# Pacing of the token scatters on the GpSimd queue in a two-layer routed FFN kernel

A Trainium2 kernel in raw Bass, reviewed for correctness before it was run.

## The reference

~~~python
import numpy as np
import jax
import jax.numpy as jnp
def _softmax(x, axis=-1):
    return jax.nn.softmax(x, axis=axis)
def _gelu(x):
    return jax.nn.gelu(x, approximate=True)
def _silu(x):
    return jax.nn.silu(x)
def _sigmoid(x):
    return jax.nn.sigmoid(x)
def _layernorm(x, axis=-1, eps=1e-05):
    m = jnp.mean(x, axis=axis, keepdims=True)
    v = jnp.var(x, axis=axis, keepdims=True)
    return (x - m) / jnp.sqrt(v + eps)
def _scatter_add(tgt, idx, src, axis=0):
    return tgt.at[idx].add(src)
def _segment_sum(src, seg, n):
    return jax.ops.segment_sum(src, seg, n)
kernel_name = 'mk_adaln_ffn_d2_seqx_r8_8a9123'
def setup_inputs(seed: int=0):
    np.random.seed(seed)
    _w = jnp.asarray
    def _rec_inputs():
        import jax
        import jax.numpy as jnp
        _rk = jax.random.key(seed)
        x = -7.109e-05 + 0.9999 * jax.random.normal(jax.random.fold_in(_rk, 1), (128, 32, 256), jnp.float32)
        _lenS = 32 - jax.random.randint(jax.random.fold_in(_rk, 7), (128,), 0, max(1, 32 // 4) + 1, jnp.int32)
        _lenS2 = 32 - jax.random.randint(jax.random.fold_in(_rk, 8), (128,), 0, max(1, 32 // 4) + 1, jnp.int32)
        itok_B_0_6 = jax.random.randint(jax.random.fold_in(_rk, 11), (128,), 0, 7, jnp.int32)
        itok_B_1_198 = jax.random.randint(jax.random.fold_in(_rk, 12), (128,), 1, 199, jnp.int32)
        return (x, itok_B_0_6, itok_B_1_198)
    x, itok_B_0_6, itok_B_1_198 = _rec_inputs()
    def _L0_cond_setup():
        import jax, jax.numpy as jnp
        import numpy as np
        B, T, D_IN, D_OUT = (16, 256, 256, 256)
        N_ADAPTERS, RANK = (8, 16)
        key = jax.random.key(seed)
        k_x, k_w, k_a, k_b, k_s, k_idx = jax.random.split(key, 6)
        x = jax.random.normal(k_x, (B, T, D_IN), dtype=jnp.float32)
        W = jax.random.normal(k_w, (D_OUT, D_IN), dtype=jnp.float32) * (1.0 / np.sqrt(D_IN))
        A = jax.random.normal(k_a, (N_ADAPTERS, RANK, D_IN), dtype=jnp.float32) * 0.02
        Bm = jax.random.normal(k_b, (N_ADAPTERS, D_OUT, RANK), dtype=jnp.float32) * 0.02
        scalings = jnp.ones((N_ADAPTERS,), dtype=jnp.float32)
        adapter_idx = jax.random.randint(k_idx, (B,), 0, N_ADAPTERS, dtype=jnp.int32)
        return {'x': x, 'W': W, 'A': A, 'Bm': Bm, 'scalings': scalings, 'adapter_idx': adapter_idx}
    _L0_cond_all = _L0_cond_setup()
    _L0_cond_in = {k: v for k, v in _L0_cond_all.items() if k in ('W', 'A', 'Bm', 'scalings')}
    del _L0_cond_all
    def _L0_ffn_setup():
        import jax, jax.numpy as jnp
        import numpy as np
        TOP_K = 2
        NUM_EXPERTS = 8
        ROUTE_SCALE = 1.0
        key = jax.random.key(seed)
        ks = jax.random.split(key, 8)
        bs, slen, dim, hidden, E = (4, 128, 256, 128, NUM_EXPERTS)
        s = 0.02
        return {'x': jax.random.normal(ks[0], (bs, slen, dim), jnp.float32), 'gate_w': jax.random.normal(ks[1], (E, dim), jnp.float32) * s, 'w1': jax.random.normal(ks[2], (E, hidden, dim), jnp.float32) * s, 'w2': jax.random.normal(ks[3], (E, dim, hidden), jnp.float32) * s, 'w3': jax.random.normal(ks[4], (E, hidden, dim), jnp.float32) * s, 'ws1': jax.random.normal(ks[5], (hidden, dim), jnp.float32) * s, 'ws2': jax.random.normal(ks[6], (dim, hidden), jnp.float32) * s, 'ws3': jax.random.normal(ks[7], (hidden, dim), jnp.float32) * s}
    _L0_ffn_all = _L0_ffn_setup()
    _L0_ffn_in = {k: v for k, v in _L0_ffn_all.items() if k in ('gate_w', 'w1', 'w2', 'w3', 'ws1', 'ws2', 'ws3')}
    del _L0_ffn_all
    def _L1_cond_setup():
        import jax, jax.numpy as jnp
        import numpy as np
        B, C, T = (128, 32, 256)
        S, D = (200, 32)
        key = jax.random.key(seed)
        k1, k2, k3 = jax.random.split(key, 3)
        x = jax.random.normal(k1, (B, C, T), dtype=jnp.float32)
        conditions = jax.random.randint(k2, (B,), 0, S, dtype=jnp.int64)
        weights = jax.random.normal(k3, (S, C, D), dtype=jnp.float32) / jnp.sqrt(jnp.float32(C))
        return {'x': x, 'conditions': conditions, 'weights': weights}
    _L1_cond_all = _L1_cond_setup()
    _L1_cond_in = {k: v for k, v in _L1_cond_all.items() if k in ('weights',)}
    del _L1_cond_all
    def _L1_ffn_setup():
        import jax, jax.numpy as jnp
        import numpy as np
        ACT_BITS = 8
        HIDDEN = 256
        INTERMEDIATE = 512
        EPS = 1e-05
        def fwht(x):
            shape = x.shape
            n = shape[-1]
            x = x.reshape(-1, n)
            h = 1
            while h < n:
                x = x.reshape(-1, n // (2 * h), 2, h)
                a, b = (x[:, :, 0, :], x[:, :, 1, :])
                x = jnp.stack((a + b, a - b), axis=2).reshape(-1, n)
                h *= 2
            return (x * (1.0 / np.sqrt(n))).reshape(shape)
        def _ste(x, q):
            return x + jax.lax.stop_gradient(q - x)
        def act_quant(x, bits):
            qb = float(2 ** (bits - 1) - 1)
            scale = qb / jnp.clip(jnp.max(jnp.abs(x), axis=-1, keepdims=True), EPS, None)
            q = jnp.clip(jnp.round(x * scale), -qb, qb) / scale
            return _ste(x, q)
        def weight_quant(w):
            scale = jnp.clip(jnp.mean(jnp.abs(w)), EPS, None)
            q = jnp.clip(jnp.round(w / scale), -1.0, 1.0) * scale
            return _ste(w, q)
        def hbitlinear(x, w, bits):
            xq = act_quant(fwht(x), bits)
            wq = weight_quant(w)
            return jnp.einsum('bsd,fd->bsf', xq, wq)
        key = jax.random.key(seed)
        k1, k2, k3 = jax.random.split(key, 3)
        hidden_states = jax.random.normal(k1, (4, 512, HIDDEN), dtype=jnp.float32)
        w_up = jax.random.normal(k2, (INTERMEDIATE, HIDDEN), dtype=jnp.float32) * 0.02
        w_down = jax.random.normal(k3, (HIDDEN, INTERMEDIATE), dtype=jnp.float32) * 0.02
        return {'hidden_states': hidden_states, 'w_up': w_up, 'w_down': w_down}
    _L1_ffn_all = _L1_ffn_setup()
    _L1_ffn_in = {k: v for k, v in _L1_ffn_all.items() if k in ('w_up', 'w_down')}
    del _L1_ffn_all
    return {'x': x, 'itok_B_0_6': itok_B_0_6, 'itok_B_1_198': itok_B_1_198, 'L0_cond_W': _L0_cond_in['W'], 'L0_cond_A': _L0_cond_in['A'], 'L0_cond_Bm': _L0_cond_in['Bm'], 'L0_cond_scalings': _L0_cond_in['scalings'], 'L0_ffn_gate_w': _L0_ffn_in['gate_w'], 'L0_ffn_w1': _L0_ffn_in['w1'], 'L0_ffn_w2': _L0_ffn_in['w2'], 'L0_ffn_w3': _L0_ffn_in['w3'], 'L0_ffn_ws1': _L0_ffn_in['ws1'], 'L0_ffn_ws2': _L0_ffn_in['ws2'], 'L0_ffn_ws3': _L0_ffn_in['ws3'], 'L1_cond_weights': _L1_cond_in['weights'], 'L1_ffn_w_up': _L1_ffn_in['w_up'], 'L1_ffn_w_down': _L1_ffn_in['w_down']}
def reference(x, itok_B_0_6, itok_B_1_198, L0_cond_W, L0_cond_A, L0_cond_Bm, L0_cond_scalings, L0_ffn_gate_w, L0_ffn_w1, L0_ffn_w2, L0_ffn_w3, L0_ffn_ws1, L0_ffn_ws2, L0_ffn_ws3, L1_cond_weights, L1_ffn_w_up, L1_ffn_w_down):
    import jax
    import jax.numpy as jnp
    def _L0_cond_ref(x, W, A, Bm, scalings, adapter_idx):
        import jax, jax.numpy as jnp
        import numpy as np
        B, T, D_IN, D_OUT = (16, 256, 256, 256)
        N_ADAPTERS, RANK = (8, 16)
        H = jnp.einsum('btd,od->bto', x, W)
        A_b = A[adapter_idx]
        B_b = Bm[adapter_idx]
        s_b = scalings[adapter_idx]
        xa = jnp.einsum('btd,brd->btr', x, A_b)
        delta = jnp.einsum('btr,bor->bto', xa, B_b)
        delta = jax.lax.stop_gradient(delta * s_b[:, None, None])
        return H + delta
    def _L0_ffn_ref(x, gate_w, w1, w2, w3, ws1, ws2, ws3):
        import jax, jax.numpy as jnp
        import numpy as np
        TOP_K = 2
        NUM_EXPERTS = 8
        ROUTE_SCALE = 1.0
        bs, slen, dim = x.shape
        xf = x.reshape(-1, dim)
        logits = (xf @ gate_w.T).astype(jnp.float32)
        scores = jax.nn.sigmoid(logits)
        top_scores, sel_idx = jax.lax.top_k(scores, TOP_K)
        top_scores = top_scores * ROUTE_SCALE
        routed = jnp.zeros_like(xf)
        for k in range(TOP_K):
            xs = xf * top_scores[:, k][:, None]
            h1 = jnp.einsum('td,ehd->teh', xs, w1)
            h3 = jnp.einsum('td,ehd->teh', xs, w3)
            h = jax.nn.silu(h1) * h3
            onehot = jax.nn.one_hot(sel_idx[:, k], NUM_EXPERTS, dtype=h.dtype)
            routed = routed + jnp.einsum('teh,te,edh->td', h, onehot, w2)
        shared = jax.nn.silu(xf @ ws1.T) * (xf @ ws3.T) @ ws2.T
        out = (shared + routed).reshape(bs, slen, dim)
        return out
    def _L1_cond_ref(x, conditions, weights):
        import jax, jax.numpy as jnp
        import numpy as np
        B, C, T = (128, 32, 256)
        S, D = (200, 32)
        w = weights[conditions]
        return jnp.einsum('bct,bcd->bdt', x, w)
    def _L1_ffn_ref(hidden_states, w_up, w_down):
        import jax, jax.numpy as jnp
        import numpy as np
        ACT_BITS = 8
        HIDDEN = 256
        INTERMEDIATE = 512
        EPS = 1e-05
        def fwht(x):
            shape = x.shape
            n = shape[-1]
            x = x.reshape(-1, n)
            h = 1
            while h < n:
                x = x.reshape(-1, n // (2 * h), 2, h)
                a, b = (x[:, :, 0, :], x[:, :, 1, :])
                x = jnp.stack((a + b, a - b), axis=2).reshape(-1, n)
                h *= 2
            return (x * (1.0 / np.sqrt(n))).reshape(shape)
        def _ste(x, q):
            return x + jax.lax.stop_gradient(q - x)
        def act_quant(x, bits):
            qb = float(2 ** (bits - 1) - 1)
            scale = qb / jnp.clip(jnp.max(jnp.abs(x), axis=-1, keepdims=True), EPS, None)
            q = jnp.clip(jnp.round(x * scale), -qb, qb) / scale
            return _ste(x, q)
        def weight_quant(w):
            scale = jnp.clip(jnp.mean(jnp.abs(w)), EPS, None)
            q = jnp.clip(jnp.round(w / scale), -1.0, 1.0) * scale
            return _ste(w, q)
        def hbitlinear(x, w, bits):
            xq = act_quant(fwht(x), bits)
            wq = weight_quant(w)
            return jnp.einsum('bsd,fd->bsf', xq, wq)
        h = hbitlinear(hidden_states, w_up, ACT_BITS)
        h = jnp.square(jax.nn.relu(h))
        return hbitlinear(h, w_down, ACT_BITS)
    x = x + _L0_ffn_ref(_L0_cond_ref(x, L0_cond_W, L0_cond_A, L0_cond_Bm, L0_cond_scalings, itok_B_0_6), L0_ffn_gate_w, L0_ffn_w1, L0_ffn_w2, L0_ffn_w3, L0_ffn_ws1, L0_ffn_ws2, L0_ffn_ws3)
    x = x + _L1_ffn_ref(_L1_cond_ref(x, itok_B_1_198, L1_cond_weights), L1_ffn_w_up, L1_ffn_w_down)
    return x
_drawn_inputs = setup_inputs
def setup_inputs(seed=0):
    import zlib
    import numpy as np
    out = dict(_drawn_inputs(seed))
    spreads = {'L0_cond_scalings': (1.0, 0.2)}
    factors = {}
    for name, (base, spread) in spreads.items():
        noise = np.random.default_rng([zlib.crc32(name.encode()), seed]).standard_normal(out[name].shape)
        drawn = base * np.exp(spread * noise) if base else spread * noise
        out[name] = jnp.asarray(drawn.astype(out[name].dtype))
    for name, factor in factors.items():
        out[name] = (out[name] * factor).astype(out[name].dtype)
    return out
~~~

## The kernel before

This version passed the check below.

Parts that the change does not touch are left out, as marked.

~~~python
from contextlib import ExitStack
import concourse.bass as bass
from concourse import mybir
F32 = mybir.dt.float32
F32R = mybir.dt.float32r
BF16 = mybir.dt.bfloat16
I32 = mybir.dt.int32
I8 = mybir.dt.int8
ALU = mybir.AluOpType
ACT = mybir.ActivationFunctionType
AX = mybir.AxisListType
P = 128
NT = 4096
TB = 512
NBLK = NT // TB
TPS = 16
PHASES = ((4, 25), (8, 46))
GROUP_SIZES = (2, 2, 2, 2)
SEGMENTS = (4, 8)
NPH = len(PHASES)
PARTS = len(SEGMENTS)
BIGGEST = max(SEGMENTS[0], SEGMENTS[1] - SEGMENTS[0])
ENDS = [b for b, _ in PHASES]
NE = 8
STILES = 47
TILES = [n for _, n in PHASES]
PAIRS = [(n + 1) // 2 for n in TILES]
FIRST_PAIR = [sum(PAIRS[:p]) for p in range(NPH + 1)]
ALL_PAIRS = sum(PAIRS)
TILES_OF = [min(2, n - 2 * i) for n in TILES for i in range((n + 1) // 2)]
CARRIED = [(8 * _e - sum(TILES[:-1]) + NE) // 2 for _e in SEGMENTS]
CARRIED[-1] = PAIRS[-1]
NSH = 2 * NBLK
NST = NSH + ALL_PAIRS
D = 256
HID = 512
MAGIC = 12582912.0
EPS = 1e-5
SAT = 17.4
QB = 127.0
C_G, C_R = 1024, 1808
PITCH = D + NE
C_W, C_A, C_B, C_S = 0, 2 * PITCH, 3 * PITCH, 4 * PITCH
C_V = C_S + 768
C_E = C_V + 256
EW = 768
C_END = C_E + NE * EW
TIME = {
# ... lines 49 to 270 left out
        232.2205, 239.5742, 254.1097, 257.0577, 282.6368, 291.6484, 296.7767, 302.4125, 312.4405, 321.1583, 325.9356,
        329.1962, 337.5412, 338.4131, 341.2762, 342.1917],
    "finish_scale": [
        217.8572, 237.6014, 250.0512, 255.9835, 276.7865, 281.3289, 288.7139, 303.4955, 308.4895, 314.4045, 318.1695,
        318.3045, 338.7657, 338.9007, 339.0357, 339.1707],
    "finish": [
        233.3044, 240.7987, 255.1935, 258.1415, 287.3184, 296.9003, 297.8605, 304.8460, 313.6145, 322.2421, 327.0781,
        334.6882, 339.3057, 340.0957, 342.3601, 343.2756],
    "store": [
        234.5126, 244.0571, 256.1055, 259.0535, 290.3241, 297.8123, 298.7725, 305.7580, 314.5265, 323.1541, 327.9901,
        335.6002, 340.2177, 341.0077, 343.2721, 344.1876],
    "y_half": [
        198.7819, 208.2533, 217.0427, 228.0976, 243.8971, 250.7087, 261.7494, 263.0443, 268.7704, 277.6395, 285.8839,
        288.4819, 301.7640, 305.5238, 314.6550, 318.6193],
    "y_fly": [
        199.2029, 199.5414, 208.6898, 209.0283, 217.5187, 217.9922, 228.5186, 228.8571, 244.3627, 244.7012, 251.1297,
        251.4682, 262.4725, 262.8110, 263.4653, 263.8038, 269.3425, 271.1025, 278.1370, 278.4755, 286.6414, 286.9799,
        289.1189, 289.4574, 302.8185, 303.1570, 308.1510, 308.6245, 315.0760, 315.4145, 319.0403, 319.3788],
    "stage2": [
        209.8063, 210.4163, 219.9932, 220.6032, 235.7749, 236.3849, 243.1472, 243.7572, 261.2570, 261.8670, 268.1270,
        268.7370, 274.5415, 275.1515, 278.8139, 279.6939, 286.0314, 288.1084, 294.0698, 296.2948, 299.9880, 300.5980,
        305.6360, 306.5160, 319.9873, 320.5973, 325.8626, 326.4726, 329.3536, 329.9636, 333.4727, 334.0827],
}
SET = [0, 1, 0, 1, 0, 1, 2, 3, 0, 1, 2, 3, 0, 1, 2, 3]
PAIRS_AFTER = (0, 0, 0, 0, 0, 4, 9, 0)
STEPS = []
for _b in range(NBLK):
    STEPS += [(True, 2 * _b), (True, 2 * _b + 1)]
    _n = sum(PAIRS_AFTER[:_b])
    STEPS += [(False, _n + _j) for _j in range(PAIRS_AFTER[_b] if _b < NBLK - 1 else ALL_PAIRS - _n)]
PLACE = {v: _i for _i, v in enumerate(STEPS)}
NX = 4
GROUPS = [(sum(GROUP_SIZES[:_i]), _n) for _i, _n in enumerate(GROUP_SIZES)]
NG = len(GROUPS)
GROUPS_OF = {_f + _n: _i + 1 for _i, (_f, _n) in enumerate(GROUPS)}
LAST_GROUP = [GROUPS_OF[_e] for _e in ENDS]
FED = sorted([(_t + 2.2, "a") for _t in TIME["s_up"] + TIME["up"]] + [(_t + 0.8, "h0w") for _t in TIME["h0w"]])
LEAD = 1.5
def products_by(t):
    done = [n for end, n in FED if end <= t - LEAD]
    return (done[-1], done.count(done[-1])) if done else None
RING = 4
CAP = NT + P
WORD = 8
RAW = 5
XLATE = 4
WORDS = [(n + WORD - 1) // WORD for n in TILES]
W_MAX = max(WORDS)
WARM = 16
def adapter_moe_quant_ffn(nc, xT, x, adapter, cond, WA, WE, scal, cw, wuT, wdT, consts, consts16, out):
    with ExitStack() as ctx:
        def sb(name, shape, dt=F32):
            return ctx.enter_context(nc.sbuf_tensor(name, shape, dt))
        def pb(name):
            return ctx.enter_context(nc.psum_tensor(name, [P, 512], F32))
        def sem(name):
            return ctx.enter_context(nc.semaphore(name))
        gd = nc.dram_tensor("gd", (P, 1024), F32, kind="Internal").ap()
        hs = nc.dram_tensor("hs", (NE * CAP, PITCH), F32, kind="Internal").ap()
        ys = [nc.dram_tensor(f"ys{i}", (n * P, D), F32, kind="Internal").ap()
              for i, n in enumerate((TILES[0] + 2 * CARRIED[0], TILES[1]))]
        WH = sb("WH", [P, C_END], F32R)
        WL = sb("WL", [P, C_END], F32R)
        X1 = sb("X1", [P, 4 * NBLK, D])
        CON = sb("CON", [P, 313])
        IDENT, HADF = CON[:, 0:128], CON[:, 128:256]
        W8, EIDX, SLOT0 = CON[:, 256:264], CON[:, 264:265], CON[:, 265:265 + STILES]
        TILE0 = CON[:, 265:265 + WORD * W_MAX]
        OCTAL = sb("OCTAL", [P, W_MAX, WORD])
        C16 = sb("C16", [P, 3, P], BF16)
        LOWER, ONES16, IDB = C16[:, 0, :], C16[:, 1, :], C16[:, 2, :]
        ONES = sb("ONES", [P, P])
        IDXC = sb("IDXC", [P, 1], I32)
        SCAL = sb("SCAL", [P, 1])
        MASK = sb("MASK", [P, P])
        GS = sb("GS", [P, 11, P])
        XR1 = sb("XR1", [P, 2, TB])
        G4 = sb("G4", [P, 4, 16])
        MCB = sb("MCB", [P, P], BF16)
        SM = sb("SM", [P, 8, NE])
        PB = sb("PB", [P, PARTS + 1, 4, 2 * NE])
        LEN = sb("LEN", [P, PARTS + 1, NE])
        FILLED = sb("FILLED", [P, PARTS, NE + 1])
        START = sb("START", [P, PARTS + 1, NE])
        LINE = sb("LINE", [P, PARTS + 1, NE + 1])
        JUMP = sb("JUMP", [P, PARTS + 1, NE])
        OVER = sb("OVER", [P, max(WORD * W_MAX, 8 * BIGGEST) * NE])
        POSF = sb("POSF", [P, 2, 4 * NBLK])
        POS = sb("POS", [P, 2, 4 * NBLK], I32)
        BASE = sb("BASE", [P, NG + 1, NE])
        TAIL = sb("TAIL", [P, NE], I32)
        ZERO = sb("ZERO", [P, PITCH])
        SCOL = sb("SCOL", [P, 3, 2])
        EXF = sb("EXF", [P, 3 + PARTS, WORD * W_MAX])
        EX = sb("EX", [P, NPH, W_MAX], I32)
        ROWF = sb("ROWF", [P, 2 + PARTS, WORD * W_MAX])
        ROW = sb("ROW", [P, NPH, WORD * W_MAX], I32)
        POSY = sb("POSY", [P, 2, 4 * NBLK], I32)
        EDGE = sb("EDGE", [P, NE, 2])
        MOVE = sb("MOVE", [P, 1 + 2 * NE])
        STEP = sb("STEP", [P, 2 * NE])
        SUMS = sb("SUMS", [P, 2, 4 * BIGGEST])
        WU = sb("WU", [P, 2, HID], BF16)
        WD = sb("WD", [P, 4, D], BF16)
        SW = sb("SW", [P, 9])
        XIN = sb("XIN", [P, NX, 2, PITCH])
        YS = sb("YS", [P, 2, 2, D])
        XSH = sb("XSH", [P, 2, 2, 2 * P], F32R)
        XSL = sb("XSL", [P, 2, 2, 2 * P], F32R)
        T = sb("T", [P, 3, 2 * P])
        HH = sb("HH", [P, 3, 2 * P], F32R)
        HL = sb("HL", [P, 3, 2 * P], F32R)
        XFLAT = XIN[:, :, :, :].rearrange("p a b d -> p (a b d)")
        GATH = XFLAT[:, 2 * HID:4 * HID]
        WUR = XFLAT[:, 0:2 * HID].rearrange("p (k n) -> p k n", k=2)
        WDR = YS[:, :, :, :].rearrange("p a b d -> p (a b) d")
        RAWE = X1[:, 4 * XLATE:, :].rearrange("p t d -> p (t d)")[:, 0:RAW * EW].rearrange("p (e n) -> p e n", e=RAW)
        ZR = sb("ZR", [P, 6144], F32R)
        ZF = sb("ZF", [P, 6656])
        def zr(a, n):
            return ZR[:, a:a + n]
        def zf(a, n):
            return ZF[:, a:a + n]
        XH = zr(0, 2048).rearrange("p (a k t) -> p a k t", a=2, k=2)
        XL = zr(2048, 2048).rearrange("p (a k t) -> p a k t", a=2, k=2)
        XAH = zr(4096, 1024).rearrange("p (a t) -> p a t", a=2)
        XAL = zr(5120, 1024).rearrange("p (a t) -> p a t", a=2)
        HT = zf(0, 4 * RING * PITCH).rearrange("p (t d) -> p t d", d=PITCH)
        FOLDW = zf(4 * RING * PITCH, 512).rearrange("p (o d) -> p o d", o=2)
        FOLDB = zf(4 * RING * PITCH + 512, 256).rearrange("p (o d) -> p o d", o=2)
        RAWA, RAWB = zf(0, C_G), zf(C_G, C_R - C_G)
        XR = zf(5120, 1024).rearrange("p (k t) -> p k t", k=2)
        XR = [XR, XR1[:, :, :]]
        XA = zf(6144, 512)
        IDXI = XA[:, 0:P].bitcast(I32)
        def cut(v, c):
            return v.rearrange("p (c t) -> p c t", c=c)
        BD = zf(5120, 1024).rearrange("p (a t d) -> p a t d", a=2, t=4)
        SETS = [(cut(zf(1024 * i, 1024), 4), cut(zf(2048 + 1024 * i, 1024), 4),
                 cut(zf(6144 + 256 * i, 256).bitcast(BF16), 2), zf(4096 + 512 * i, 384).bitcast(I8),
                 sb(f"ST{i}", [P, 9, 2])) for i in range(2)]
        first2 = X1[:, 0:8, :].rearrange("p t d -> p (t d)")
        spare = [(first2[:, 0:1024], first2[:, 1024:2048]),
                 (YS[:, :, :, :].rearrange("p a b d -> p (a b d)"), GS[:, :, :].rearrange("p a b -> p (a b)")[:, 0:1024])]
        tiles = T[:, :, :].rearrange("p a n -> p (a n)")
        SETS += [(cut(spare[i][0], 4), cut(spare[i][1], 4),
                  cut(tiles[:, 256 * i:256 * i + 256].bitcast(BF16), 2),
                  XFLAT[:, 512 * i:512 * i + 384].bitcast(I8), sb(f"ST{2 + i}", [P, 9, 2])) for i in range(2)]
        UP = [pb(f"UP{i}") for i in range(2)]
        DN, LB, TR, HT2 = pb("DN"), pb("LB"), pb("TR"), pb("HT2")
        AUX = [pb(f"AUX{i}") for i in range(2)]
        names = ("con had c16 idc idi scl cg gw mag out wq "
                 "wh wl ft fc fo fh fl fw shh shl mask "
                 "xh xl xa xam xah xal h0w h0 hto glf gsil gch rank pl pt pos bs ext tl sco sct zr zs hom xt xth xtl "
                 "a sil t3 ht hh hl acc x1s ye bdz "
                 "y yh yb f st1 q1 q1t q1c up rl sq sq2 bf bf2 g st2 q2 q2t q2c dn fs fin "
                 "wsum wtot sw wt").split()
        S = {n: sem("s_" + n) for n in names}
        s_wa = [sem(f"s_wa{i}") for i in range(2)]
        s_we = [sem(f"s_we{i}") for i in range(NE)]
        s_x = [sem(f"p_x{i}") for i in range(NBLK)]
        s_bd = [sem(f"p_bd{i}") for i in range(2)]
        s_xi = [sem(f"p_xi{i}") for i in range(NX)]
        s_xr = [sem(f"p_xr{i}") for i in range(2)]
        s_st = [sem(f"p_st{i}") for i in range(RING)]
        s_y = [sem(f"p_y{i}") for i in range(2)]
        s_g = [[sem(f"p_g{k}{i}") for i in range(4)] for k in range(2)]
        s_o = [sem(f"p_o{i}") for i in range(2 * NBLK)]
        plan = {e: [] for e in ("sync", "gpsimd", "scalar", "vector", "tensor")}
        def put(engine, t, fn):
            plan[engine].append((t, len(plan[engine]), fn))
        used, when = {}, {}
        def at(engine, name, key, fn, i=0):
            k = used.get(name, 0)
            used[name] = k + 1
            t = when[(name, key, i)] = TIME[name][k]
            put(engine, t, fn)
        EARLY = -1000
        def load_first(e):
            e.dma_start(RAWA, WA[:, 0:C_G]).then_inc(s_wa[0], 16)
            e.dma_start(XR[0], xT.rearrange("(k p) t -> p k t", p=P)[:, :, 0:TB]).then_inc(s_xr[0], 16)
            e.dma_start(RAWB, WA[:, C_G:C_R]).then_inc(s_wa[1], 16)
            e.dma_start(IDXI, adapter.partition_broadcast(P)).then_inc(S["idi"], 16)
        put("sync", EARLY, load_first)
        def load_small(e):
            e.dma_start(CON[:, 0:P], consts[:, 0:P]).then_inc(S["con"], 16)
            e.dma_start(CON[:, 2 * P:313], consts[:, 2 * P:313]).then_inc(S["con"], 16)
            e.dma_start(IDXC[:, :], cond.rearrange("(p a) -> p a", a=1)).then_inc(S["idc"], 16)
            e.dma_start(SCAL[:, :], scal).then_inc(S["scl"], 16)
            e.wait_ge(S["mag"], 4)
            e.activation(ZERO[:, 0:1], ZERO[:, 0:1], ACT.Silu).then_inc(S["zs"], 1)
# ... lines 462 to 480 left out
        def gather(e):
# ... lines 482 to 490 left out
            e.wait_ge(S["xl"], 2)
            e.indirect_dma_start(GATH, None, cw, bass.IndirectOffsetOnAxis(ap=IDXC[:, 0:1], axis=0))\
             .then_inc(S["cg"], 16)
        put("gpsimd", EARLY, gather)
# ... lines 495 to 498 left out
        def parts(i):
            if i == 0:
                four = [w[:, 0:C_S].rearrange("p (a n) -> p a n", n=PITCH)[:, :, 0:D] for w in (WH, WL)]
                return (*four, RAWA.rearrange("p (a n) -> p a n", n=D))
            if i == 1:
                return WH[:, C_V:C_E], WL[:, C_V:C_E], RAWB[:, 2 * NE + 512:]
            a = C_E + (i - 2) * EW
            return WH[:, a:a + EW], WL[:, a:a + EW], RAWE[:, (i - 2) % RAW, :]
        def split_hi(e, i):
            e.wait_ge(s_wa[i] if i < 2 else s_we[i - 2], 16)
            hi, _, raw = parts(i)
            e.activation(hi, raw, ACT.Copy).then_inc(S["wh"], 1)
# ... lines 511 to 615 left out
        def ternary(e):
# ... lines 617 to 624 left out
            e.wait_ge(S["sw"], 4)
            e.tensor_scalar(SW[:, 7:8], SW[:, 8:9], EPS / QB, None, ALU.mult).then_inc(S["sw"], 1)
            n = 0
            for raw, q, c in ((WUR, WU, 4), (WDR, WD, 5)):
# ... lines 629 to 631 left out
                e.wait_ge(S["wt"], n + 2)
                e.tensor_scalar(q[:, :, :], raw, -1.0, None, ALU.max).then_inc(S["wt"], 1)
                n += 3
        at("vector", "ternary", 0, ternary)
        def down_free(e, s):
            if s > 0:
                shared, i = STEPS[s - 1]
                e.wait_ge(S["x1s" if shared else "ye"], i + 1)
        def scattered(e, b):
            e.wait_ge(s_st[b % RING], 16 * 8 * (b // RING + 1))
        def plan_adapter(b):
# ... lines 643 to 658 left out
            def x_hi(e):
                e.wait_ge(s_xr[b % 2], 16 * (b // 2 + 1))
                if b >= 2:
                    e.wait_ge(S["xa"], b - 1)
                    e.wait_ge(S["h0w"], 4 * (b - 1))
                    e.wait_ge(S["a"], PLACE[True, 2 * b - 3] + 1)
                e.activation(xh, XR[b % 2], ACT.Copy).then_inc(S["xh"], 1)
# ... lines 666 to 702 left out
            at("vector", "xa_lo", b, xa_lo)
            def h0w(e, t):
                e.wait_ge(S["xl"], b + 1)
                if b == 0:
# ... lines 707 to 711 left out
                for k in range(2):
                    c = slice(C_W + k * PITCH, C_W + (k + 1) * PITCH)
                    for xx, w in ((xh, WH), (xl, WH), (xh, WL)):
                        mm = e.matmul(AUX[t % 2][:, 0:PITCH], xx[:, k, tok], w[:, c], start=(n == 0), stop=False,
                                      skip_group_check=True)
                        n += 1
                mm.then_inc(S["h0w"], 1)
            def h0(e, t):
                e.wait_ge(S["xal"], b + 1)
                e.wait_ge(S["h0w"], 4 * b + t + 1)
                tok, c = slice(t * P, (t + 1) * P), slice(C_B, C_B + PITCH)
                for n, (xx, w) in enumerate(((xah, WH), (xal, WH), (xah, WL))):
# ... lines 724 to 750 left out
            for h in range(2):
                m = 2 * b + h
                s = PLACE[True, m]
                tk = slice(h * 256, h * 256 + 256)
                def s_up(e, s=s, tk=tk):
                    e.wait_ge(S["xal"], b + 1)
                    if b == 0:
                        e.wait_ge(S["shl"], 2)
                    if s >= 2:
                        e.wait_ge(S["t3"], s - 1)
                    for i in range(2):
                        n = 0
# ... lines 763 to 773 left out
                def s_silu(e, s=s):
                    e.wait_ge(S["a"], s + 1)
                    if s >= 3:
                        e.wait_ge(S["hl"], s - 2)
                    e.activation(T[:, s % 3, :], UP[s % 2][:, 0:256], ACT.Silu).then_inc(S["sil"], 1)
                def s_times3(e, s=s):
                    e.wait_ge(S["sil"], s + 1)
                    e.tensor_tensor(T[:, s % 3, :], UP[s % 2][:, 256:512], T[:, s % 3, :], ALU.mult).then_inc(S["t3"], 1)
                def s_h_hi(e, s=s):
                    e.wait_ge(S["t3"], s + 1)
                    if s >= 3:
                        e.wait_ge(S["acc"], s - 2)
                    e.activation(HH[:, s % 3, :], T[:, s % 3, :], ACT.Copy).then_inc(S["hh"], 1)
                def s_h_lo(e, s=s):
                    e.wait_ge(S["hh"], s + 1)
                    e.tensor_tensor(HL[:, s % 3, :], T[:, s % 3, :], HH[:, s % 3, :].bitcast(F32), ALU.subtract)\
                     .then_inc(S["hl"], 1)
                def s_down(e, s=s):
                    e.wait_ge(S["hl"], s + 1)
                    if b == 0:
                        e.wait_ge(S["wl"], 2)
                    down_free(e, s)
                    for c in range(2):
                        for n, (hh, w) in enumerate(((HH, WH), (HL, WH), (HH, WL))):
                            mm = e.matmul(DN[:, c * D:(c + 1) * D], hh[:, s % 3, c * P:(c + 1) * P],
                                          w[:, C_V:C_E], start=(n == 0), stop=(n == 2))
                    mm.then_inc(S["acc"], 1)
                def s_out(e, s=s, m=m, h=h):
                    e.wait_ge(S["acc"], s + 1)
                    if h == 0:
                        e.wait_ge(s_x[b], 16)
                    v = X1[:, 2 * m:2 * m + 2, :].rearrange("p t d -> p (t d)")
                    e.tensor_tensor(v, DN[:, :], v, ALU.add).then_inc(S["x1s"], 1)
                at("tensor", "s_up", b, s_up, h)
                at("scalar", "s_silu", b, s_silu, h)
# ... lines 809 to 813 left out
        def plan_route(g):
            b0, blocks = GROUPS[g]
            GT = 4 * blocks
# ... lines 817 to 832 left out
            def c(i):
                return g4(i).unsqueeze(2).broadcast_to([P, GT, NE])
            def nonzero(e):
                e.wait_ge(S["glf"], b0 + blocks)
# ... lines 837 to 844 left out
            def sigmoid(e):
                link(e, e.reciprocal(f(4), f(1)))
                e.wait_ge(S["gsil"], g + 1)
                link(e, e.tensor_tensor(f(5), f(2), f(4), ALU.mult))
                link(e, e.tensor_scalar(f(6), f(1), SAT, None, ALU.is_ge))
                link(e, e.scalar_tensor_tensor(out=f(3), in0=f(5), scalar=1.0, in1=f(6), op0=ALU.min, op1=ALU.max))
            at("vector", "sigmoid", g, sigmoid)
            def pick(e, j, sc, base):
# ... lines 853 to 857 left out
                if j == 0:
                    link(e, e.scalar_tensor_tensor(out=f(7), in0=f(6), scalar=-4.0, in1=f(3), op0=ALU.mult, op1=ALU.add))
                else:
                    link(e, e.tensor_tensor(MCB[:, cols], f(6), f(10), ALU.add))
            at("vector", "top1", g, lambda e: pick(e, 0, 3, 4))
# ... lines 863 to 872 left out
                m, w = MCB[:, cols], GT * NE
                e.matmul(LB[:, 0:w], LOWER, m, start=True, stop=False, skip_group_check=True)
                for t in range(GT):
                    mt = m[:, t * NE:(t + 1) * NE]
                    mm = e.matmul(LB[:, w:w + NE], ONES16, mt, start=False, stop=(t == GT - 1), skip_group_check=True)
                    if t < GT - 1:
                        k = GT - 1 - t
                        e.matmul(LB[:, (t + 1) * NE:w].rearrange("p (t e) -> p t e", e=NE), ONES16,
                                 mt.unsqueeze(1).broadcast_to([P, k, NE]), start=False, stop=(t == GT - 2),
                                 skip_group_check=True)
                mm.then_inc(S["rank"], 1)
            at("tensor", "rank", g, rank)
            filled = BASE[:, g, :]
            def place(e):
                k = [6 * g]
                def link(ins):
                    k[0] += 1
                    ins.then_inc(S["pl"], 1)
                    e.wait_ge(S["pl"], k[0])
                e.wait_ge(S["rank"], g + 1)
                if g == 0:
                    e.wait_ge(S["bs"], 1)
                w = GT * NE
                link(e.tensor_tensor(r(0), LB[:, 0:w].rearrange("p (t e) -> p t e", e=NE),
                                     filled.unsqueeze(1).broadcast_to([P, GT, NE]), ALU.add))
                link(e.tensor_tensor(BASE[:, g + 1, :], LB[:, w:w + NE], filled, ALU.add))
                for j, m in ((0, 6), (1, 10)):
                    link(e.tensor_tensor(r(4 + j), r(0), r(m), ALU.mult))
                    link(e.tensor_reduce(POSF[:, j, tiles], r(4 + j), AX.X, ALU.add))
                e.tensor_copy(POS[:, :, tiles], POSF[:, :, tiles]).then_inc(S["pos"], 1)
            at("vector", "place", g, place)
            def scatter(e, t, k):
                b = b0 + t // 4
                if t == 0 and k == 0:
                    e.wait_ge(S["pos"], g + 1)
                    e.wait_ge(S["sco"], g + 1)
                due = products_by(when[("scatter", g, 2 * t + k)])
                e.wait_ge(S[due[0]], due[1])
                e.indirect_dma_start(hs, bass.IndirectOffsetOnAxis(ap=POS[:, k, t0 + t:t0 + t + 1], axis=0),
                                     HT[:, slot + t, :], None).then_inc(s_st[b % RING], 16)
            for t in range(GT):
                for k in range(2):
                    at("gpsimd", "scatter", g, lambda e, t=t, k=k: scatter(e, t, k), 2 * t + k)
        links = [0]
        def link(e, ins):
            links[0] += 1
            ins.then_inc(S["pt"], 1)
            e.wait_ge(S["pt"], links[0])
        def whole(e, out, rows, bias):
            link(e, e.tensor_scalar(SM[:, 4, :], rows, bias, 1.0 / P, ALU.add, ALU.mult))
            link(e, e.tensor_scalar(SM[:, 5, :], SM[:, 4, :], MAGIC, None, ALU.add))
            link(e, e.tensor_scalar(out, SM[:, 5, :], MAGIC, float(P), ALU.subtract, ALU.mult))
        def running(e, length, k):
            link(e, e.tensor_copy(PB[:, k, 0, NE:2 * NE], length))
            for i, d in enumerate((1, 2, 4)):
                link(e, e.tensor_tensor(PB[:, k, i + 1, NE:2 * NE], PB[:, k, i, NE:2 * NE], PB[:, k, i, NE - d:2 * NE - d],
                                        ALU.add))
        def spread(e, k, n, filled, jump):
            over = OVER[:, 0:n * NE].rearrange("p (i e) -> p i e", e=NE)
            link(e, e.tensor_tensor(over, filled.unsqueeze(1).broadcast_to([P, n, NE]),
                                    TILE0[:, 0:n].unsqueeze(2).broadcast_to([P, n, NE]), ALU.is_le))
            link(e, e.tensor_reduce(EXF[:, k, 0:n], over, AX.X, ALU.add))
            link(e, e.tensor_tensor(over, over, jump.unsqueeze(1).broadcast_to([P, n, NE]), ALU.mult))
            link(e, e.tensor_reduce(ROWF[:, k, 0:n], over, AX.X, ALU.add))
        def tables(e, p, n, number, rows, line):
            words = n // WORD
            link(e, e.scalar_tensor_tensor(out=EXF[:, PARTS + 1, 0:n], in0=number, scalar=float(NE - 1),
                                           in1=OCTAL[:, 0:words, :].rearrange("p w j -> p (w j)"), op0=ALU.min, op1=ALU.mult))
            link(e, e.tensor_reduce(EXF[:, PARTS + 2, 0:words], EXF[:, PARTS + 1, 0:n].rearrange("p (w j) -> p w j", j=WORD), AX.X, ALU.add))
            e.tensor_copy(EX[:, p, 0:words], EXF[:, PARTS + 2, 0:words]).then_inc(S["ext"], 1)
            link(e, e.scalar_tensor_tensor(out=ROWF[:, PARTS + 1, 0:n], in0=rows, scalar=line, in1=TILE0[:, 0:n],
                                           op0=ALU.add, op1=ALU.add))
            e.tensor_scalar(ROW[:, p, 0:n], ROWF[:, PARTS + 1, 0:n], BASE[:, LAST_GROUP[p], NE - 1:NE], None, ALU.min)\
             .then_inc(S["ext"], 1)
        ORIGIN = BASE[:, 0, :]
# ... lines 948 to 969 left out
        def plan_homes(p):
            lo, hi = 4 * (SEGMENTS[p - 1] if p else 0), 4 * SEGMENTS[p]
            n = hi - lo
            def home(e):
                pieces = ((ORIGIN, LINE[:, PARTS, 0:NE], 0), (START[:, 0, :], LINE[:, 0, 0:NE], P * TILES[0]),
                          (START[:, 1, :], LINE[:, 1, 0:NE], 0))
                if p:
                    pieces = ((START[:, 0, :], LINE[:, 0, 0:NE], 0), pieces[2])
                else:
                    pieces = pieces[0:2]
                for i, (start, line, slot) in enumerate(pieces):
# ... lines 981 to 992 left out
        def plan_segment(c):
            n = WORD * WORDS[1]
            length, filled, line, jump = LEN[:, c, :], FILLED[:, c, :], LINE[:, c, :], JUMP[:, c, :]
            end = BASE[:, GROUPS_OF[SEGMENTS[c]], :]
            def count(e):
                e.wait_ge(S["pl"], 6 * GROUPS_OF[SEGMENTS[c]])
                if c == PARTS - 1:
                    e.tensor_copy(TAIL[:, :], end).then_inc(S["tl"], 1)
                link(e, e.tensor_tensor(SM[:, 0, :], end, START[:, c, :], ALU.subtract))
                whole(e, length, SM[:, 0, :], 63.5)
# ... lines 1003 to 1044 left out
        def plan_pair(r):
# ... lines 1046 to 1083 left out
            def scol(e):
                e.wait_ge(s_xi[r % NX], arrived)
                if r >= 3:
                    e.wait_ge(S["t3"], PLACE[False, r - 3] + 1)
                if i == 0:
                    expert_words(e, mybir.EngineType.Activation, mine)
# ... lines 1090 to 1116 left out
            at("vector", "xt_lo", r + 0, xt_lo)
            def up(e):
                if r == 0:
                    e.wait_ge(S["wl"], NE + 2)
                e.wait_ge(S["xtl"], r + 1)
                e.wait_ge(S["t3"], s - 1)
                for c in range(tiles):
                    n = 0
# ... lines 1125 to 1135 left out
            def silu(e):
                e.wait_ge(S["a"], s + 1)
                e.wait_ge(S["hl"], s - 2)
                e.wait_ge(S["sct"], r + 1)
                for c in range(tiles):
                    ins = e.activation(tv[:, c, :], upv[:, c, 0, :], ACT.Silu, scale=SCOL[:, r % 3, c:c + 1])
                ins.then_inc(S["sil"], 1)
            at("scalar", "silu", r + 1, silu)
            def times3(e):
                e.wait_ge(S["sil"], s + 1)
                for c in range(tiles):
                    ins = e.scalar_tensor_tensor(out=tv[:, c, :], in0=upv[:, c, 1, :], scalar=SCOL[:, r % 3, c:c + 1],
                                                 in1=tv[:, c, :], op0=ALU.mult, op1=ALU.mult)
                ins.then_inc(S["t3"], 1)
            at("vector", "times3", r + 1, times3)
            hb = HT2[:, 0:n]
            def ht(e):
                e.wait_ge(S["t3"], s + 1)
                bank_free(e, "HT2", ("ht", r + 1, 0))
                for c in range(tiles):
                    mm = e.transpose(hb[:, c * P:(c + 1) * P], T[:, s % 3, c * P:(c + 1) * P], IDENT)
                mm.then_inc(S["ht"], 1)
            at("tensor", "ht", r + 1, ht)
            def h_hi(e):
                e.wait_ge(S["ht"], r + 1)
                e.wait_ge(S["acc"], s - 2)
                e.activation(HH[:, s % 3, 0:n], hb, ACT.Copy).then_inc(S["hh"], 1)
            at("scalar", "h_hi", r + 2, h_hi)
            def h_lo(e):
                e.wait_ge(S["hh"], s + 1)
                e.tensor_tensor(HL[:, s % 3, 0:n], hb, HH[:, s % 3, 0:n].bitcast(F32), ALU.subtract)\
                 .then_inc(S["hl"], 1)
            at("vector", "h_lo", r + 2, h_lo)
            def down(e):
                e.wait_ge(S["hl"], s + 1)
                down_free(e, s)
                for c in range(tiles):
                    cols = bass.ds(expert(first, 2 * i + c) * EW + (C_E + 512), 256)
                    for j, (hh, w) in enumerate(((HH, WH), (HL, WH), (HH, WL))):
                        mm = e.matmul(DN[:, c * D:(c + 1) * D], hh[:, s % 3, c * P:(c + 1) * P],
                                      w[:, cols], start=(j == 0), stop=(j == 2))
                mm.then_inc(S["acc"], 1)
            at("tensor", "down", r + 2, down)
            def y_out(e):
                e.wait_ge(S["acc"], s + 1)
                if r == 0:
                    e.wait_ge(S["wt"], 6)
                if r >= 2:
                    e.wait_ge(s_y[r % 2], put)
                e.activation(YS[:, r % 2, 0:tiles, :], DN[:, 0:tiles * D].rearrange("p (c d) -> p c d", c=tiles),
                             ACT.Copy).then_inc(S["ye"], 1)
            at("scalar", "y_out", r + 2, y_out)
            def y_put(e):
                e.wait_ge(S["ye"], r + 1)
                for k, slot in homes(r):
                    e.dma_start(ys[k][slot * P:slot * P + n, :].rearrange("(c q) d -> q c d", q=P), YS[:, r % 2, 0:tiles, :])\
# ... lines 1192 to 1196 left out
        def plan_collect(p):
            first_block = SEGMENTS[p - 1] if p else 0
            for t in range(4 * (SEGMENTS[p] - first_block)):
                tt = 4 * first_block + t
                q, n = tt % 4, tt // 4
                def collect(e, k, t=t, tt=tt, q=q, n=n):
                    if k == 0:
                        if t == 0:
                            e.wait_ge(S["hom"], p + 1)
                            puts_done(e, FIRST_PAIR[-2] + CARRIED[p])
                        e.wait_ge(S["x1s"], tt // 2 + 1)
                        if n > 0:
                            e.wait_ge(s_g[0][q], 16 * n)
# ... lines 1210 to 1218 left out
        def clear_bd(e):
            e.wait_ge(S["xl"], NBLK)
            e.memset(BD, 0.0).then_inc(S["bdz"], 1)
        at("gpsimd", "clear_bd", 1, clear_bd)
        def plan_layer2(b):
# ... lines 1224 to 1239 left out
            def steps_done(e):
                e.wait_ge(S["acc"], NST)
                if ss == 2:
                    for c in range(4):
# ... lines 1244 to 1246 left out
            def load_bd(e):
                if blk == 0:
                    e.wait_ge(S["gw"], 16)
                    e.wait_ge(S["bdz"], 1)
                if blk >= 2:
                    e.wait_ge(S["y"], 2 * (blk - 1))
# ... lines 1253 to 1280 left out
            def y_fly(e, j):
                e.wait_ge(S["yh"], b + 1)
                e.tensor_tensor(R[:, j, :], yv[:, 0, :], R[:, 2, :], ALU.subtract if j else ALU.add).then_inc(S["yb"], 1)
            at("tensor", "mix", b, mix)
            at("scalar", "y_half", b, y_half)
# ... lines 1286 to 1321 left out
            def round1(e, t):
# ... lines 1323 to 1327 left out
                elif t == 0:
                    e.wait_ge(S["acc"], NST)
                e.activation(Q1[:, t, :], pa[:, t * D:(t + 1) * D], ACT.Identity, scale=st(2)[:, t:t + 1])\
                 .then_inc(S["q1"], 1)
# ... lines 1332 to 1347 left out
            def turn1_out(e):
                e.wait_ge(S["q1t"], b + 1)
                if pv:
                    e.wait_ge(S["up"], 2 * pv)
                elif ss < 2:
                    e.wait_ge(S["xal"], NBLK)
                else:
                    e.wait_ge(S["acc"], NST)
                e.activation(Q1T[:, :, :], pairs1, ACT.Copy).then_inc(S["q1c"], 1)
            at("scalar", "turn1_out", b, turn1_out)
            both = ((pa, pa_name), (pc, pc_name))
            def wide(e, j):
# ... lines 1360 to 1363 left out
                for c in (2 * j, 2 * j + 1):
                    for k in range(2):
                        mm = e.matmul(both[j][0][:, (c % 2) * 256:(c % 2 + 1) * 256], WU[:, k, c * P:(c + 1) * P],
                                      Q1T[:, k, :], start=(k == 0), stop=(k == 1))
                mm.then_inc(S["up"], 1)
            def relu(e, j):
                e.wait_ge(S["up"], 2 * b + j + 1)
                if j == 0:
                    e.wait_ge(S["f"], b + 1)
# ... lines 1373 to 1385 left out
            def stage(e, j):
# ... lines 1387 to 1390 left out
                e.tensor_tensor(U[:, 2 * j:2 * j + 2, :], R[:, 0:2, :], R[:, 2:4, :],
                                ALU.subtract if j else ALU.add).then_inc(S["bf"], 1)
            for j in range(2):
                at("vector", "stage", b, lambda e, j=j: stage(e, j), j)
# ... lines 1395 to 1471 left out
        def uses():
            table = []
            def use(bank, row, name, i, reader, count):
                table.append((bank, when[(name, row, i)], (name, row, i), reader, count))
            table.append(("AUX0", when[("weight_total", 0, 0)], ("weight_total", 0, 0), "sw", 1))
# ... lines 1477 to 1499 left out
        BANKS = [((AUX[0], "AUX0"), (LB, "LB")), ((AUX[1], "AUX1"), (LB, "LB")),
                 ((UP[0], "UP0"), (TR, "TR")), ((UP[1], "UP1"), (HT2, "HT2"))]
        FROM_STEPS = {"UP0": ("t3", NST), "UP1": ("t3", NST), "TR": ("xtl", ALL_PAIRS), "HT2": ("hl", NST)}
# ... lines 1503 to 1561 left out
def kernel(x, itok_B_0_6, itok_B_1_198, L0_cond_W, L0_cond_A, L0_cond_Bm, L0_cond_scalings, L0_ffn_gate_w,
# ... lines 1563 to 1606 left out
    for name, a in ins:
        a = np.ascontiguousarray(a)
        arrays["in_" + name] = a
        args.append(nc.dram_tensor("in_" + name, a.shape, mb.dt.from_np(a.dtype), kind="ExternalInput").ap())
    out = nc.dram_tensor("out_0", (4096, 256), mb.dt.float32, kind="ExternalOutput").ap()
# ... lines 1612 to 1615 left out
~~~

## The change

The 64 indirect scatters that place routed rows in `hs` should leave the GpSimd queue at a measured rate instead of in bursts. The earlier version held each one until TensorE had reached a product count looked up from the time table. The new version drops that lookup and puts a fixed-length `memset` of a scratch tile `PACE` before each scatter. A new semaphore `pac` chains the memsets, so each one starts only when the previous one has finished.

~~~diff
--- before.py
+++ after.py
@@ -303,13 +303,8 @@
 GROUPS = [(sum(GROUP_SIZES[:_i]), _n) for _i, _n in enumerate(GROUP_SIZES)]
 NG = len(GROUPS)
 GROUPS_OF = {_f + _n: _i + 1 for _i, (_f, _n) in enumerate(GROUPS)}
 LAST_GROUP = [GROUPS_OF[_e] for _e in ENDS]
-FED = sorted([(_t + 2.2, "a") for _t in TIME["s_up"] + TIME["up"]] + [(_t + 0.8, "h0w") for _t in TIME["h0w"]])
-LEAD = 1.5
-def products_by(t):
-    done = [n for end, n in FED if end <= t - LEAD]
-    return (done[-1], done.count(done[-1])) if done else None
 RING = 4
 CAP = NT + P
 WORD = 8
 RAW = 5
@@ -359,8 +354,9 @@
         POS = sb("POS", [P, 2, 4 * NBLK], I32)
         BASE = sb("BASE", [P, NG + 1, NE])
         TAIL = sb("TAIL", [P, NE], I32)
         ZERO = sb("ZERO", [P, PITCH])
+        PACE = sb("PACE", [P, 512])
         SCOL = sb("SCOL", [P, 3, 2])
         EXF = sb("EXF", [P, 3 + PARTS, WORD * W_MAX])
         EX = sb("EX", [P, NPH, W_MAX], I32)
         ROWF = sb("ROWF", [P, 2 + PARTS, WORD * W_MAX])
@@ -421,9 +417,9 @@
         AUX = [pb(f"AUX{i}") for i in range(2)]
         names = ("con had c16 idc idi scl cg gw mag out wq "
                  "wh wl ft fc fo fh fl fw shh shl mask "
                  "xh xl xa xam xah xal h0w h0 hto glf gsil gch rank pl pt pos bs ext tl sco sct zr zs hom xt xth xtl "
-                 "a sil t3 ht hh hl acc x1s ye bdz "
+                 "pac a sil t3 ht hh hl acc x1s ye bdz "
                  "y yh yb f st1 q1 q1t q1c up rl sq sq2 bf bf2 g st2 q2 q2t q2c dn fs fin "
                  "wsum wtot sw wt").split()
         S = {n: sem("s_" + n) for n in names}
         s_wa = [sem(f"s_wa{i}") for i in range(2)]
@@ -905,10 +901,12 @@
                 b = b0 + t // 4
                 if t == 0 and k == 0:
                     e.wait_ge(S["pos"], g + 1)
                     e.wait_ge(S["sco"], g + 1)
-                due = products_by(when[("scatter", g, 2 * t + k)])
-                e.wait_ge(S[due[0]], due[1])
+                k_th = 2 * t0 + 2 * t + k
+                if k_th > 0:
+                    e.wait_ge(S["pac"], k_th)
+                e.memset(PACE[:, :], 0.0).then_inc(S["pac"], 1)
                 e.indirect_dma_start(hs, bass.IndirectOffsetOnAxis(ap=POS[:, k, t0 + t:t0 + t + 1], axis=0),
                                      HT[:, slot + t, :], None).then_inc(s_st[b % RING], 16)
             for t in range(GT):
                 for k in range(2):
~~~

## The check

The check is the build for the chip, then a run in the instruction-level simulator with its race detector on. The run must end, and the outputs must be finite and agree with the reference within bounds. The ways it can end:

A. it passes
B. a data race: two accesses to the same memory (SBUF, PSUM or DRAM) that nothing orders, a PSUM bank conflict among them
C. a semaphore race: a wait that different increments can meet, or an increment or clear that is not ordered with a wait and can change what the wait sees
D. deadlock or hang: instructions wait on each other for ever, whether the build finds the cycle, the simulator stops, or the run times out
E. NaN or inf turns up in an output or on the way
F. wrong values: finite, but they differ from the reference by more than the check allows
G. a read of memory that was never written or still holds another tile's data, or an access out of bounds
H. the build refuses the kernel: no space, an operand or instruction that the hardware rules do not allow, or a check of the builder such as low-precision accumulation
I. the chip stops the program with an error

## The review, before the run

**PACE.** The only writer is `e.memset(PACE[:, :], 0.0)` on GpSimd, and nothing reads the tile. The hazard is write after write between successive memsets. The Trainium skill's GPSIMD Engine Reference says consecutive Pool instructions do not synchronise the cores, so a semaphore is the safe form. `e.wait_ge(S["pac"], k_th)` supplies it for every memset but the first, which has no predecessor.

**Counts on `pac`.** `k_th = 2 * t0 + 2 * t + k`.
- `POS[:, k, t0 + t:...]` has 32 columns, so `t0` must be the global tile number: 0, 8, 16, 24.
- Each group has `GT = 8`, so `k_th` runs 0–15, 16–31, 32–47, 48–63 with no gap.
- Each memset adds one. Before memset n exactly n increments exist, all from this engine, and the wait asks for n. No other increment can meet it.

**Queue order.** This is the place that deserves the least trust. Queues are sorted by `(t, index)`, and `at` takes `TIME["scatter"][k]` in call order. A non-ascending table would make a scatter wait for a memset behind it in its own queue. That table is not shown, but the visible tables ascend. The old code also needed the order, since `pos` and `sco` are waited for only at `t == 0 and k == 0`. Equal times fall back to insertion order.

**What the removed waits ordered.** They gave GpSimd, and readers of `s_st` after it, knowledge of TensorE's `a` or `h0w` count.
- Scatter source and index: `pos` follows `place`, `rank`, the picks and `glf`. `sco` covers the score columns. Both waits remain. The `HT` copy should be covered because `glf` needs the logits, though that code is not shown.
- Reuse of `HT`: `scattered` waits for all 8 × 16 increments per block of the ring. This is unchanged.
- `clear_bd` writes `BD`, which aliases `XR[0]`. Its own `e.wait_ge(S["xl"], NBLK)` follows the last reads of that buffer.
- `collect` carries its own waits on `hom`, puts, `x1s` and `s_g`.
- First-phase reads of `hs`: four blocks give 32 tiles of rows, and at most seven are lost to partial tiles. The 25 slots are therefore full tiles, and later scatters land on other rows. Earlier scatters were not ordered against all of these reads either.
- `s_st` is shared by blocks b and b+4. The later block's scatter needs the later `HT` contents, whose writer should wait for the earlier block. The removed waits played no part in this.

No visible consumer needs the lost edge. Some waits in layer 2 and the pair loads are not shown.

**Deadlock.** Removing cross-engine waits cannot close a cycle. The added waits depend only on earlier instructions of the same queue, given ascending scatter times.

**Space.** The declared SBUF tensors come to about 205,170 bytes per partition: `WH` and `WL` 65,792, `X1` 32,768, `ZR` and `ZF` 51,200, and the rest about 55,400. `PACE` adds 2,048, giving about 207,220. The Trainium skill's SBUF page puts the usable space at about 208 KiB, or 212,992 bytes. Over 5 KB is left for padding.

**Semaphores.** There are 86 named and 56 in lists, so 142 including `pac`, against 256 in hardware. PSUM use is unchanged.

**Legality.** A GpSimd fp32 `memset` into SBUF is already used for `BD`. `products_by`, `FED` and `LEAD` have no other use in the shown code. A hidden one would stop the build.

**Numerics.** No data path changes. The same rows reach the same destinations, and only issue times move.

**Descriptors.** A group issues 16 scatters of 128 rows. The old waits counted TensorE products and not scatter completions.

Chances: A 89%, B 4%, C 1%, D 2%, E 0.5%, F 1%, G 0.5%, H 1.5%, I 0.5%.

Forecast: A

## The result

The version passed the check. It also gave the right result on a Trainium2 chip.

## Which parts matter

Each of these was run through the same check:

- the change without its part at lines 307 to 311 (from `FED = sorted([(_t + 2.2, "a") for _t in TIME["s_up"] + TIME["up"]] + [`) of the kernel before: passed the check

## Why

The version passed the full check and gave the right result on a Trainium2 chip. The change replaces one kind of wait in front of each scatter by another, so its safety rests on two points: each wait of the new chain must be met by increments made earlier in the same queue, and nothing may have needed the old edge.

**The chain on `pac`.** Each scatter step runs `k_th = 2 * t0 + 2 * t + k`, then `e.wait_ge(S["pac"], k_th)` if `k_th > 0`, then the memset with `.then_inc(S["pac"], 1)`. `GROUP_SIZES = (2, 2, 2, 2)` and `GT = 4 * blocks` give eight tiles and 16 steps per group. With `t0` at 0, 8, 16 and 24, which the 32 columns of `POS` call for, `k_th` runs from 0 to 63 without a gap. Before step n exactly n increments exist, all made earlier by the same engine, so each wait has one possible set of increments.

Small slips here would matter; none was run. A wait for `k_th + 1` comes before the memset that makes that increment on the same queue, so GpSimd would stop at the first step that waits, which is the second scatter. A `t0` that restarted in each group would let a later group's waits be met by old increments, and its memsets would no longer be chained. With no wait at all, successive memsets would write `PACE` with no semaphore between them.

**Queue order.** The chain counts in code order, while the queue is sorted by time through `put(engine, t, fn)`. The two agree only if no scatter time is lower than the one before it. The lines for that table are left out. The run ended, which fits ascending times: a later step queued before an earlier one would wait for an increment behind it on its own queue.

**The edge that went away.** The old `e.wait_ge(S[due[0]], due[1])` tied GpSimd to TensorE's `a` or `h0w` count. The scatter's index is still ordered by `e.wait_ge(S["pos"], g + 1)`, and the score columns by `e.wait_ge(S["sco"], g + 1)`. Reuse of the `HT` ring hangs on `scattered`, which waits for `16 * 8 * (b // RING + 1)`: four tiles, two picks and 16 per DMA make exactly 128 per block. `clear_bd` overwrites a region that aliases the first `XR` buffer, but waits for `S["xl"]` at `NBLK` itself. The detector reported nothing, so in the run made no access depended on the old edge alone.

**Space and removal.** `PACE` takes 2,048 bytes per partition and `pac` one semaphore. The build accepted both, so they fit; the size of the margin that is left was not printed. `FED`, `LEAD` and `products_by` are not needed by anything the build reaches, since the version without them passes. The run that keeps those lines beside the new pacing also passed, so removing them is a cleanup with no bearing on the result.

**Not settled.** No run leaves out the `pac` wait or the memset, so whether the detector would object to unchained memsets is open. Whether the memset spaces the scatters as wanted is not shown either.

## On a chip

A simulator pass leaves open how long each memset really holds back the scatters behind it: by the Trainium skill's SBUF page, GpSimd is blocked while a VectorE instruction in a 2-port perf mode holds the shared port pair, and descriptor generation on GpSimd is blocked with it. By the code this can move issue times but not the order on `pac`. The chip run gave the right result, though nothing shown says how often it was run or how fast it was.

## The review in hindsight

The forecast of A was right. The deciding step was the section "What the removed waits ordered", which listed the buffers that could have leaned on the old TensorE edge and gave for most of them a wait that remains, and for the first-phase reads of `hs` a count of full tiles; it said that some waits were not shown. The count on `pac`, from 0 to 63 with one increment each, closed the self-wait and the stale-increment cases.

The review put its least trust in the order of the scatter times, and rightly kept that conditional, because the table's lines are left out. The run agrees with ascending times. Its concern that a hidden use of `products_by` might stop the build is now closed by the pass. The arithmetic on space and semaphores agrees with the build's acceptance. No step in it is contradicted by a run.

## What to carry to other kernels

When a cross-engine wait that served for pacing is removed, list every buffer it may have ordered by accident, and find for each a wait that remains, or show that the accesses touch different bytes (in PSUM, different banks or 32-partition quadrants). When an engine paces itself with a counter, check that the wait before step n asks for exactly the n increments already made, and that queue order agrees with counting order. On GpSimd, program order alone does not keep the cores in step between instructions, and a wait on the earlier instruction's completion semaphore does order them.
